# A change to a kernel

A Trainium2 kernel in Tile for eight cores. Each change is traced through the code before it is run; then its result is given, and at the end why.

## The inputs

From the reference program:

~~~python
kernel_name = 'mk_macaron_d1_jaxref_r8_b7d470'
_drawn_inputs = setup_float32
def setup_float32(seed: int=0):
    np.random.seed(seed)
    _w = jnp.asarray
    def _L0_attn_setup():
        import jax, jax.numpy as jnp
        import numpy as np
        B, T, C = (4, 512, 128)
        H = 16
        D = C // H
        W_SCALE = 0.02
        key = jax.random.key(0)
        ks = jax.random.split(key, 9)
        inp = {'x': jax.random.normal(ks[0], (B, T, C), dtype=jnp.float32)}
        for i, nm in enumerate(['q', 'k', 'v', 'o']):
            inp[f'W{nm}'] = jax.random.normal(ks[1 + i], (C, C), dtype=jnp.float32) * W_SCALE
            inp[f'b{nm}'] = jnp.zeros((C,), dtype=jnp.float32)
        return inp
    _L0_attn_in = _L0_attn_setup()
    def _L0_ffn_setup():
        import jax, jax.numpy as jnp
        import numpy as np
        E = 8
        K = 2
        CAP_FACTOR = 1.0
        key = jax.random.key(0)
        k0, k1, k2, k3 = jax.random.split(key, 4)
        B, S, M, H = (4, 256, 128, 512)
        x = jax.random.normal(k0, (B, S, M), jnp.float32)
        wg = jax.random.normal(k1, (M, E), jnp.float32) * 0.02
        w1 = jax.random.normal(k2, (E, M, H), jnp.float32) * 0.02
        b1 = jnp.zeros((E, H), jnp.float32)
        w2 = jax.random.normal(k3, (E, H, M), jnp.float32) * 0.02
        b2 = jnp.zeros((E, M), jnp.float32)
        return {'x': x, 'wg': wg, 'w1': w1, 'b1': b1, 'w2': w2, 'b2': b2}
    _L0_ffn_in = _L0_ffn_setup()
    _d = {'L0_attn_x': _L0_attn_in['x'], 'L0_attn_Wq': _L0_attn_in['Wq'], 'L0_attn_bq': _L0_attn_in['bq'], 'L0_attn_Wk': _L0_attn_in['Wk'], 'L0_attn_bk': _L0_attn_in['bk'], 'L0_attn_Wv': _L0_attn_in['Wv'], 'L0_attn_bv': _L0_attn_in['bv'], 'L0_attn_Wo': _L0_attn_in['Wo'], 'L0_attn_bo': _L0_attn_in['bo'], 'L0_ffn_wg': _L0_ffn_in['wg'], 'L0_ffn_w1': _L0_ffn_in['w1'], 'L0_ffn_b1': _L0_ffn_in['b1'], 'L0_ffn_w2': _L0_ffn_in['w2'], 'L0_ffn_b2': _L0_ffn_in['b2']}
    _x0 = _d['L0_attn_x']
    _d['L0_attn_x'] = jax.random.normal(jax.random.fold_in(jax.random.key(0), 1), (8, 512, 128), dtype=_x0.dtype)
    del _x0
    return _d
def setup_float32(seed=0):
    import zlib
    import numpy as np
    out = dict(_drawn_inputs(seed))
    spreads = {'L0_attn_bq': (0.0, 2.0),
     'L0_attn_bk': (0.0, 2.0),
     'L0_attn_bv': (0.0, 0.369),
     'L0_attn_bo': (0.0, 0.1),
     'L0_ffn_b1': (0.0, 0.381),
     'L0_ffn_b2': (0.0, 0.1)}
    factors = {'L0_attn_Wq': 37.826, 'L0_attn_Wk': 23.844, 'L0_attn_Wv': 8.0}
    for name, (base, spread) in spreads.items():
        noise = np.random.default_rng([zlib.crc32(name.encode()), seed]).standard_normal(out[name].shape)
        drawn = base * np.exp(spread * noise) if base else spread * noise
        out[name] = jnp.asarray(drawn.astype(out[name].dtype))
    for name, factor in factors.items():
        out[name] = (out[name] * factor).astype(out[name].dtype)
    return out
def setup_inputs():
    return {k: jnp.asarray(v).astype(jnp.bfloat16) for k, v in setup_float32(0).items()}
~~~

## The kernel

This version passes the check below.

~~~python
import ml_dtypes
import numpy as np
import concourse.bass as bass
from concourse import mybir
from concourse.kernels.custom_comms.mesh import tile_mesh_allgather_device
BF = mybir.dt.bfloat16
F32 = mybir.dt.float32
ALU = mybir.AluOpType
ACTF = mybir.ActivationFunctionType
AX = mybir.AxisListType
GROUPS = [list(range(8))]
CAP = 1024.0
def input_shard_spec():
    return {"L0_attn_x": (("core_a", "core_b", "hbm"), None, None)}
def bc(ap, axis, n):
    a = ap.unsqueeze(axis)
    shape = list(a.shape)
    shape[axis] = n
    return a.to_broadcast(shape)
def kernel(tc, ins, outs):
    nc = tc.nc
    x, out = ins["L0_attn_x"], outs[0]
    p = np.arange(128)
    ident = np.eye(128)
    lstr = (p[:, None] < p[None, :]).astype(np.float64)
    blk16 = ((p[:, None] // 8) == np.arange(16)[None, :]).astype(np.float64)
    bmask = ((p[:, None] // 8) == (p[None, :] // 8)).astype(np.float64)
    fold = np.eye(128)
    fold[127, :] = -1.0
    fold[:, 127] = 0.0
    ctab = nc.inline_tensor(
        np.concatenate([ident, fold, lstr, bmask, blk16], 1).astype(ml_dtypes.bfloat16), name="ctab"
    )
    lt = np.zeros((8, 8, 128), np.float32)
    for me in range(8):
        lt[me, :me, :] = 1.0
    ltab = nc.inline_tensor(lt.astype(ml_dtypes.bfloat16), name="ltab")
    with (
        tc.sbuf_pool(name="const", bufs=1) as cp,
        tc.sbuf_pool(name="work", bufs=1) as wp,
        tc.sbuf_pool(name="hp", bufs=8) as hp,
        tc.sbuf_pool(name="xgp", bufs=3) as xgp,
        tc.psum_pool(name="pu", bufs=2) as pu,
        tc.psum_pool(name="py", bufs=1) as py,
        tc.psum_pool(name="pm", bufs=3) as pm,
    ):
        x_bf = cp.tile([128, 4, 128], BF, name="x_bf")
        xr = x[:, :, :].rearrange("b (p j) c -> p (b j) c", p=128)
        ct = cp.tile([128, 528], BF, name="ct")
        wg = cp.tile([128, 8], BF, name="wg")
        w1r = cp.tile([128, 8, 512], BF, name="w1r")
        w1 = cp.tile([128, 8, 512], BF, name="w1")
        w2 = cp.tile([128, 8, 4, 128], BF, name="w2")
        wraw = cp.tile([128, 4, 128], BF, name="wraw")
        w1v = ins["L0_ffn_w1"][:, :, :].rearrange("e c h -> c e h")
        w2v = ins["L0_ffn_w2"][:, :, :].rearrange("e (p k) c -> p e k c", k=4)
        nc.sync.dma_start(out=x_bf[:, 0:2, :], in_=xr[:, 0:2, :])
        nc.scalar.dma_start(out=x_bf[:, 2:4, :], in_=xr[:, 2:4, :])
        nc.sync.dma_start(out=ct[:], in_=ctab[:, :])
        nc.scalar.dma_start(out=wg[:], in_=ins["L0_ffn_wg"][:, :])
        nc.scalar.preload_act_table_set("natural_log_exp_and_others")
        for i in range(4):
            e = slice(2 * i, 2 * i + 2)
            nc.sync.dma_start(out=w1r[:, e, :], in_=w1v[:, e, :])
        idn, fld, lst, bm, b16 = ct[:, 0:128], ct[:, 128:256], ct[:, 256:384], ct[:, 384:512], ct[:, 512:528]
        pid = nc.gpsimd.partition_id()
        lme = cp.tile([8, 128], BF, name="lme")
        nc.gpsimd.dma_start(out=lme[:], in_=ltab[bass.ds(pid, 1), :, :].rearrange("o r p -> (o r) p"))
        b2s = cp.tile([8, 128], BF, name="b2s")
        nc.sync.dma_start(out=w1[127:128, :, :], in_=ins["L0_ffn_b1"][:, :].unsqueeze(0))
        nc.sync.dma_start(out=b2s[:], in_=ins["L0_ffn_b2"][:, :])
        nc.sync.dma_start(out=w2[:, 0:2, :, :], in_=w2v[:, 0:2, :, :])
        bkv = cp.tile([2, 256], BF, name="bkv")
        nc.gpsimd.memset(bkv[:, 0:128], 1.0)
        nc.gpsimd.memset(bkv[:, 128:256], 0.0)
        bq2 = cp.tile([2, 128], BF, name="bq2")
        nc.gpsimd.memset(bq2[:], 1.0)
        bo = cp.tile([1, 128], BF, name="bo")
        hold = cp.tile([1, 32], BF, name="hold")
        def late_loads(cnt):
            nc.sync.dma_start(out=hold[:], in_=cnt)
            nc.sync.dma_start(out=w2[:, 2:4, :, :], in_=w2v[:, 2:4, :, :])
            nc.sync.dma_start(out=w2[:, 4:8, :, :], in_=w2v[:, 4:8, :, :])
            for i, n in enumerate("qkvo"):
                nc.sync.dma_start(out=wraw[:, i, :], in_=ins["L0_attn_W" + n][:, :])
            nc.sync.dma_start(out=bkv[0:1, 0:128], in_=ins["L0_attn_bk"][:].unsqueeze(0))
            nc.sync.dma_start(out=bkv[0:1, 128:256], in_=ins["L0_attn_bv"][:].unsqueeze(0))
            nc.sync.dma_start(out=bq2[0:1, :], in_=ins["L0_attn_bq"][:].unsqueeze(0))
            nc.sync.dma_start(out=bo[:], in_=ins["L0_attn_bo"][:].unsqueeze(0))
        junk = cp.tile([128, 512], BF, name="junk")
        nc.vector.memset(junk[:], 1.0)
        one2 = cp.tile([2, 512], BF, name="one2")
        nc.vector.memset(one2[:], 1.0)
        onec = cp.tile([128, 1], BF, name="onec")
        nc.vector.memset(onec[:], 1.0)
        one8 = cp.tile([8, 128], BF, name="one8")
        nc.vector.memset(one8[:], 1.0)
        epsr = cp.tile([1, 8], BF, name="epsr")
        for e in range(8):
            nc.vector.memset(epsr[:, e : e + 1], -1e-7 * e)
        e127 = cp.tile([1, 128], BF, name="e127")
        nc.vector.memset(e127[:], 0.0)
        nc.vector.memset(e127[:, 127:128], 1.0)
        epst = cp.tile([128, 1], F32, name="epst")
        nc.vector.memset(epst[:], 1e-5)
        neg1 = cp.tile([128, 1], F32, name="neg1")
        nc.vector.memset(neg1[:], -1.0)
        H0, H1 = slice(0, 2), slice(2, 4)
        xnf = []
        for i in range(2):
            t = wp.tile([128, 4, 128], BF, name="xnf%d" % i)
            nc.gpsimd.memset(t[:, :, 127:128], 1.0)
            xnf.append(t)
        class Norm:
            def __init__(self, xin, xn, tg, ncol):
                self.xin, self.xn, self.tg, self.ncol = xin, xn, tg, ncol
                self.st = wp.tile([128, 4, 6], F32, name="st" + tg)
                self.mv = wp.tile([128, 4, 2], F32, name="mv" + tg)
                self.lg = wp.tile([128, 4], F32, name="lg" + tg)
                self.rs = wp.tile([128, 4], F32, name="rs" + tg)
                self.xt = wp.tile([128, 4, 128], BF, name="xt" + tg)
            def stats(self, js):
                for j in range(js.start, js.stop):
                    nc.vector.bn_stats(self.st[:, j, :], self.xin[:, j, :])
                for j in range(js.start, js.stop):
                    nc.vector.bn_aggr(self.mv[:, j, :], self.st[:, j, :])
                nc.scalar.activation(self.lg[:, js], self.mv[:, js, 1], ACTF.Ln, bias=epst[:])
                nc.scalar.activation(self.rs[:, js], self.lg[:, js], ACTF.Exp, scale=-0.5)
            def apply(self, js, copy=None):
                n = js.stop - js.start
                tp = pm.tile([128, n, 128], BF, name="tp", tag="m")
                for j in range(js.start, js.stop):
                    nc.vector.tensor_scalar(
                        self.xn[:, j, 0 : self.ncol], self.xin[:, j, 0 : self.ncol],
                        self.mv[:, j, 0:1], self.rs[:, j : j + 1], ALU.subtract, ALU.mult,
                    )
                    nc.tensor.transpose(tp[:, j - js.start, :], self.xn[:, j, :], idn)
                nc.vector.tensor_copy(self.xt[:, js, :], tp[:])
        NE = 3
        DVE_RELU = {(4, 1), (5, 1), (6, 1), (7, 1)}
        class Ffn:
            def __init__(self, xin, nrm, tg, res):
                self.xin, self.xt, self.tg, self.res = xin, nrm.xt, tg, res
                self.w1k = w1[:].rearrange("c e (p k) -> c e k p", k=4)
                self.hs = [None] * 8
                self.xg = {}
                self.mx = wp.tile([128, 4, 8], F32, name="mx" + tg)
                self.acc = wp.tile([128, 4, 128], F32, name="acc" + tg)
                self.lps = None
                self.xflat = self.xt[:].rearrange("c j t -> c (j t)")
            def logits(self, js):
                if self.lps is None:
                    self.lps = pm.tile([128, 4, 8], F32, name="lps" + self.tg, tag="m")
                for j in range(js.start, js.stop):
                    nc.tensor.matmul(self.lps[:, j, :], lhsT=self.xt[:, j, :], rhs=wgf[:, 0:8], start=True, stop=False)
                    nc.tensor.matmul(self.lps[:, j, :], lhsT=self.xt[:, j, :], rhs=wgf[:, 8:16], start=False, stop=True)
                for j in range(js.start, js.stop):
                    nc.vector.max(self.mx[:, j, :], self.lps[:, j, :])
            def counts(self):
                tg, mx = self.tg, self.mx
                M = wp.tile([128, 4, 2, 8], BF, name="M" + tg)
                self.M = M
                nc.vector.tensor_tensor(M[:], bc(self.lps[:], 2, 2), bc(mx[:, :, 0:2], 3, 8), ALU.is_equal)
                Mf = M[:].rearrange("p j k e -> p j (k e)")
                self.Mf = Mf
                cps = pm.tile([1, 2, 16], F32, name="cps", tag="m")
                for i in range(2):
                    nc.tensor.matmul(cps[:], lhsT=onec[:], rhs=Mf[:, 2 * i : 2 * i + 2, :], start=(i == 0), stop=(i == 1))
                cnt = wp.tile([1, 32], BF, name="cnt" + tg)
                nc.vector.tensor_copy(cnt[:], cps[:].rearrange("p i f -> p (i f)"))
                every = wp.tile([8, 32], BF, name="every" + tg)
                self.every, self.cnt = every, cnt
                with tc.collective(replica_groups=GROUPS, shared_outs=[every[:]], sems=1) as cc:
                    (recv,) = cc.sems
                    inc = cc.remote_dma_broadcast_einops(
                        every[:], cnt[:], remote_sem=recv, repeat="R p f -> S (R p) f"
                    )
                    cc.wait_inc(recv, inc, acquire=[every[:]])
            def weights(self):
                tg, mx = self.tg, self.mx
                g = wp.tile([128, 4, 2], F32, name="g" + tg)
                d = wp.tile([128, 4], F32, name="d" + tg)
                ex = wp.tile([128, 4], F32, name="ex" + tg)
                nc.vector.tensor_tensor(d[:], mx[:, :, 1], mx[:, :, 0], ALU.subtract)
                nc.scalar.activation(ex[:], d[:], ACTF.Exp)
                nc.vector.tensor_scalar(d[:], ex[:], 1.0, 2.0, ALU.add, ALU.mult)
                nc.vector.reciprocal(g[:, :, 0], d[:])
                nc.vector.tensor_tensor(g[:, :, 1], g[:, :, 0], ex[:], ALU.mult)
                self.MG = wp.tile([128, 4, 2, 8], F32, name="MG" + tg)
                nc.vector.tensor_tensor(self.MG[:], self.M[:], bc(g[:], 3, 8), ALU.mult)
            def positions(self):
                Mf = self.Mf
                self.pos = pm.tile([128, 4, 16], F32, name="pos", tag="m")
                for j in range(4):
                    nc.tensor.matmul(self.pos[:], lhsT=lst, rhs=bc(Mf[:, j, :], 1, 4), start=(j == 0), stop=False)
                for j in range(3):
                    nc.tensor.matmul(self.pos[:, j + 1 : 4, :], lhsT=idn, rhs=bc(Mf[:, j, :], 1, 3 - j), start=False, stop=False)
            def gates(self):
                tg, every, pos = self.tg, self.every, self.pos
                for i in range(2):
                    nc.tensor.matmul(pos[:], lhsT=lme[:], rhs=bc(every[:, 16 * i : 16 * i + 16], 1, 4), start=False, stop=False)
                    nc.tensor.matmul(
                        pos[:, :, 8:16], lhsT=one8[:], rhs=bc(every[:, 16 * i : 16 * i + 8], 1, 4), start=False, stop=(i == 1)
                    )
                V = wp.tile([128, 4, 16], F32, name="V" + tg)
                nc.vector.scalar_tensor_tensor(
                    V[:], pos[:], CAP, self.MG[:].rearrange("p j k e -> p j (k e)"), ALU.is_lt, ALU.mult
                )
                self.Gb = wp.tile([128, 4, 8], BF, name="Gb" + tg)
                nc.vector.tensor_tensor(self.Gb[:], V[:, :, 0:8], V[:, :, 8:16], ALU.add)
                self.G = wp.tile([128, 4, 8], F32, name="G" + tg)
                nc.vector.tensor_tensor(self.G[:], V[:, :, 0:8], V[:, :, 8:16], ALU.add)
            def gate_rows(self):
                gtp = pm.tile([8, 4, 128], F32, name="gtp", tag="m")
                for j in range(4):
                    nc.tensor.matmul(gtp[:, j, :], lhsT=self.Gb[:, j, :], rhs=idn, start=True, stop=True)
                self.gt = wp.tile([8, 4, 128], BF, name="gt" + self.tg)
                nc.vector.tensor_copy(self.gt[:], gtp[:])
            def gated(self, e):
                gb = pm.tile([128, 4, 128], F32, name="gb", tag="m")
                for j in range(4):
                    nc.tensor.matmul(
                        gb[:, j, :], lhsT=self.Gb[:, j, e : e + 1].to_broadcast([128, 128]), rhs=idn, start=True, stop=True
                    )
                xg = xgp.tile([128, 4, 128], BF, name="xg", tag="xg")
                nc.vector.tensor_tensor(xg[:], gb[:], self.xt[:], ALU.mult)
                self.xg[e] = xg[:].rearrange("c j t -> c (j t)")
            def up(self, e, a):
                if a == 0:
                    self.hs[e] = hp.tile([128, 4, 512], BF, name="h", tag="h")
                ps = pu.tile([128, 2, 512], F32, name="ups", tag="u")
                for i in range(2):
                    nc.tensor.matmul(
                        ps[:, i, :], lhsT=self.w1k[:, e, 2 * a + i, :], rhs=self.xg.get(e, self.xflat), start=True, stop=True
                    )
                h = self.hs[e][:, 2 * a : 2 * a + 2, :]
                if (e, a) in DVE_RELU:
                    nc.vector.tensor_scalar(h, ps[:], 0.0, None, ALU.max)
                else:
                    nc.scalar.activation(h, ps[:], ACTF.Relu)
            def down(self, o, e, j, start, stop):
                for k in range(4):
                    nc.tensor.matmul(
                        o, lhsT=self.hs[e][:, k, 128 * j : 128 * j + 128], rhs=w2[:, e, k, :],
                        start=start and k == 0, stop=stop and k == 3,
                    )
            def early_down(self, e, j):
                if j == 0:
                    self.yp = pm.tile([128, 4, 128], F32, name="yp", tag="m")
                self.down(self.yp[:, j, :], e, j, True, True)
                if j == 3:
                    for i in range(4):
                        nc.vector.scalar_tensor_tensor(
                            self.acc[:, i, :], self.yp[:, i, :], self.G[:, i, e : e + 1],
                            (self.xin if e == 0 else self.acc)[:, i, :], ALU.mult, ALU.add,
                        )
            def add(self, js, y):
                nc.vector.tensor_tensor(self.res[:, js, :], y, self.acc[:, js, :], ALU.add)
            def run(self, after01, after2, after3, extra=lambda u: None):
                todo = []
                def fill(u, n):
                    while todo and n > 0 and todo[0][0] <= u:
                        _, k, fn = todo.pop(0)
                        fn()
                        n -= k
                yt = {}
                def acc_down(y, e, j, start, stop):
                    def fn():
                        if y not in yt:
                            if y == "A":
                                yt[y] = py.tile([128, 2, 128], F32, name="yA", tag="y")
                            else:
                                yt[y] = pm.tile([128, 1, 128], F32, name="y" + y, tag="m")
                        jj = j if y == "A" else 0
                        if start:
                            nc.tensor.matmul(yt[y][:, jj, :], lhsT=self.gt[:, j, :], rhs=b2s[:], start=(jj == 0), stop=False)
                        self.down(yt[y][:, jj, :], e, j, False, stop)
                    return fn
                for u in range(16):
                    e, a = u // 2, u % 2
                    self.up(e, a)
                    extra(u)
                    if u == 0:
                        self.weights()
                    if u == 1:
                        self.positions()
                    if u == 2:
                        self.gates()
                        self.gated(3)
                    if u >= 5 and a == 0 and e + 2 < 8:
                        self.gated(e + 2)
                    if u == 5:
                        self.gated(4)
                    if u == 8:
                        self.gate_rows()
                    if a == 1:
                        if e < NE:
                            for j in range(4):
                                todo.append((u + 2, 4, (lambda e=e, j=j: self.early_down(e, j))))
                        elif e < 7:
                            for j in range(2):
                                todo.append((u + 2, 4, acc_down("A", e, j, e == NE, False)))
                    if u >= 3:
                        fill(u, 8)
                fill(99, 999)
                for e in range(NE, 7):
                    acc_down("C", e, 2, e == NE, False)()
                for e in range(NE, NE + 2):
                    acc_down("D", e, 3, e == NE, False)()
                for j in range(2):
                    acc_down("A", 7, j, False, j == 1)()
                self.add(H0, yt["A"][:])
                after01()
                acc_down("C", 7, 2, False, True)()
                self.add(slice(2, 3), yt["C"][:])
                for e in range(NE + 2, 8):
                    acc_down("D", e, 3, False, e == 7)()
                after2()
                self.add(slice(3, 4), yt["D"][:])
                after3()
        ENG = {mybir.EngineType.SP, mybir.EngineType.PE, mybir.EngineType.Activation, mybir.EngineType.DVE}
        with tc.manual_schedule(engines=ENG):
            def keep_warm(n):
                warm = py.tile([128, 512], F32, name="warm", tag="y")
                for i in range(n):
                    nc.tensor.matmul(warm[:], lhsT=junk[:, 0:128], rhs=junk[:], start=True, stop=True)
            keep_warm(6)
            n1 = Norm(x_bf, xnf[0], "1", 127)
            n1.stats(H0)
            n1.stats(H1)
            wgp = pm.tile([128, 8], F32, name="wgp", tag="m")
            nc.tensor.matmul(wgp[:], lhsT=e127[:], rhs=epsr[:], start=True, stop=False)
            nc.tensor.matmul(wgp[:], lhsT=fld, rhs=wg[:], start=False, stop=True)
            wgf = cp.tile([128, 16], BF, name="wgf")
            x1 = wp.tile([128, 4, 128], F32, name="x1")
            f1 = Ffn(x_bf, n1, "1", x1)
            def fold_w1(e, on_act):
                wps = pm.tile([128, 512], F32, name="wps", tag="m")
                nc.tensor.matmul(wps[:], lhsT=fld, rhs=w1r[:, e, :], start=True, stop=True)
                if on_act:
                    nc.scalar.activation(w1[0:127, e, :], wps[0:127, :], ACTF.Copy)
                else:
                    nc.vector.tensor_copy(w1[0:127, e, :], wps[0:127, :])
            n1.apply(H0)
            nc.vector.tensor_copy(wgf[:, 0:8], wgp[:])
            nc.vector.tensor_tensor(wgf[:, 8:16], wgp[:], wgf[:, 0:8], ALU.subtract)
            n1.apply(H1)
            fold_w1(0, True)
            fold_w1(1, True)
            f1.logits(H0)
            f1.logits(H1)
            f1.counts()
            late_loads(f1.cnt[:])
            fold_w1(2, True)
            keep_warm(4)
            def fold_rest(u):
                if u == 0:
                    fold_w1(3, False)
                if u == 1:
                    fold_w1(4, False)
                if u in (4, 5, 6):
                    fold_w1(u + 1, True)
            xn2 = wp.tile([128, 4, 128], BF, name="xn2")
            n2 = Norm(x1, xn2, "2", 128)
            xt2 = n2.xt
            fq = wp.tile([128, 512], BF, name="fq")
            eq = wp.tile([128, 512], F32, name="eq")
            rq = wp.tile([128, 512], F32, name="rq")
            fk = wp.tile([128, 4, 128], BF, name="fk")
            ek = wp.tile([128, 4, 128], F32, name="ek")
            rk = wp.tile([128, 4, 128], F32, name="rk")
            vv = wp.tile([128, 4, 144], BF, name="vv")
            nc.gpsimd.memset(vv[:, :, 128:144], 1.0)
            wt = cp.tile([128, 4, 128], BF, name="wt")
            def prep_attn():
                wps = pm.tile([128, 4, 128], BF, name="wtp", tag="m")
                for i in range(4):
                    nc.tensor.transpose(wps[:, i, :], wraw[:, i, :], idn)
                nc.scalar.activation(wt[:], wps[:], ACTF.Copy)
            kq = {}
            def project(js):
                n = js.stop - js.start
                kps = pu.tile([128, n, 256], F32, name="kps", tag="u")
                for i in range(n):
                    j = js.start + i
                    nc.tensor.matmul(kps[:, i, :], lhsT=one2[:, 0:128], rhs=bkv[:], start=True, stop=False)
                    nc.tensor.matmul(kps[:, i, :], lhsT=xt2[:, j, :], rhs=wt[:, 1:3, :].rearrange("c w o -> c (w o)"), start=False, stop=True)
                qps = pm.tile([128, 128 * n], F32, name="qps", tag="m")
                nc.tensor.matmul(qps[:], lhsT=bq2[:], rhs=one2[:, 0 : 128 * n], start=True, stop=False)
                nc.tensor.matmul(qps[:], lhsT=wt[:, 0, :], rhs=xt2[:, js, :].rearrange("c j t -> c (j t)"), start=False, stop=True)
                kq[js.start] = kps, qps
            def phi1(js):
                kps, qps = kq[js.start]
                ts = slice(128 * js.start, 128 * js.stop)
                nc.vector.tensor_scalar(rk[:, js, :], kps[:, :, 0:128], 1.0, None, ALU.min)
                nc.scalar.activation(ek[:, js, :], rk[:, js, :], ACTF.Exp, bias=neg1[:])
            def phi2(js):
                kps, qps = kq[js.start]
                ts = slice(128 * js.start, 128 * js.stop)
                nc.scalar.activation(vv[:, js, 0:128], kps[:, :, 128:256], ACTF.Copy)
                nc.vector.tensor_tensor(fk[:, js, :], ek[:, js, :], kps[:, :, 0:128], ALU.max)
                nc.scalar.activation(rq[:, ts], qps[:], ACTF.Relu, bias=1.0, scale=-1.0)
                nc.scalar.activation(eq[:, ts], rq[:, ts], ACTF.Exp, scale=-1.0)
            def phi3(js):
                kps, qps = kq[js.start]
                ts = slice(128 * js.start, 128 * js.stop)
                nc.vector.tensor_tensor(fq[:, ts], eq[:, ts], qps[:], ALU.max)
            def f1_a01():
                n2.stats(H0)
                prep_attn()
            def f1_a2():
                n2.stats(slice(2, 3))
                n2.apply(H0)
            def f1_a3():
                n2.stats(slice(3, 4))
                project(H0)
                phi1(H0)
                n2.apply(H1)
                phi2(H0)
                keep_warm(4)
                project(H1)
                phi1(H1)
                phi3(H0)
                phi2(H1)
            f1.run(f1_a01, f1_a2, f1_a3, fold_rest)
            kv = pm.tile([128, 144], F32, name="kv", tag="m")
            keep_warm(4)
            for j in range(4):
                nc.tensor.matmul(kv[:], lhsT=fk[:, j, :], rhs=vv[:, j, :], start=(j == 0), stop=(j == 3))
            kvm = wp.tile([128, 144], BF, name="kvm")
            nc.vector.tensor_tensor(kvm[:], kv[:], ct[:, 384:528], ALU.mult)
            phi3(H1)
            keep_warm(2)
            o = wp.tile([128, 4, 128], BF, name="o")
            den = wp.tile([128, 4, 16], F32, name="den")
            rden = wp.tile([128, 4, 16], F32, name="rden")
            ot = wp.tile([128, 4, 128], BF, name="ot")
            x2 = wp.tile([128, 4, 128], F32, name="x2")
            n3 = Norm(x2, xnf[1], "3", 127)
            x3 = wp.tile([128, 4, 128], BF, name="x3")
            f2 = Ffn(x2, n3, "3", x3)
            nps, aps = {}, {}
            for js in (H0, H1):
                nps[js.start] = pu.tile([128, 2, 144], F32, name="nps", tag="u")
                for i in range(2):
                    j = js.start + i
                    nc.tensor.matmul(nps[js.start][:, i, :], lhsT=fq[:, 128 * j : 128 * j + 128], rhs=kvm[:], start=True, stop=True)
            keep_warm(4)
            otps = {}
            for js in (H0, H1):
                np_ = nps[js.start]
                nc.vector.tensor_scalar(den[:, js, :], np_[:, :, 128:144], 1e-6, None, ALU.max)
                nc.vector.reciprocal(rden[:, js, :], den[:, js, :])
                nc.vector.tensor_tensor(
                    o[:, js, :].rearrange("p j (h e) -> p j h e", h=16),
                    np_[:, :, 0:128].rearrange("p j (h e) -> p j h e", h=16),
                    bc(rden[:, js, :], 3, 8),
                    ALU.mult,
                )
                otp = pm.tile([128, 2, 128], BF, name="otp", tag="m")
                for i in range(2):
                    j = js.start + i
                    nc.tensor.transpose(otp[:, i, :], o[:, j, :], idn)
                nc.scalar.activation(ot[:, js, :], otp[:], ACTF.Copy)
                keep_warm(2)
                ap_ = pm.tile([128, 2, 128], F32, name="aps", tag="m")
                aps[js.start] = ap_
                for i in range(2):
                    j = js.start + i
                    nc.tensor.matmul(ap_[:, i, :], lhsT=one2[0:1, 0:128], rhs=bo[:], start=True, stop=False)
                    nc.tensor.matmul(ap_[:, i, :], lhsT=ot[:, j, :], rhs=wt[:, 3, :], start=False, stop=True)
            keep_warm(4)
            for js in (H0, H1):
                nc.vector.tensor_tensor(x2[:, js, :], aps[js.start][:], x1[:, js, :], ALU.add)
                n3.stats(js)
            keep_warm(4)
            n3.apply(H0)
            n3.apply(H1)
            f2.logits(H0)
            keep_warm(2)
            f2.logits(H1)
            f2.counts()
            keep_warm(2)
            f2.run(lambda: None, lambda: None, lambda: None)
        every = cp.tile([128, 8, 512], BF, name="gath")
        tile_mesh_allgather_device(
            tc, every[:], x3[:].rearrange("p j c -> p (j c)"), "R p f -> S p R f", replica_groups=GROUPS
        )
        nc.sync.dma_start(out=out[:, :, :].rearrange("r (p j) c -> p r (j c)", p=128), in_=every[:])
~~~

## The check

Each version is built for the chip and then run in the instruction-level simulator with its race detector on. The run must end, and the outputs must be finite and agree with the reference within bounds. A version can fail by a data race, a semaphore race, a deadlock, NaN or inf, wrong values, a read of memory that it has not written, or a refusal by the build. The simulator fills memory that was never written with NaN and refuses most reads of bytes that still belong to an earlier tile. Tile gives a tile its slot at its first write; tiles of one tag take their slots in the order in which the code first writes them, while other ready work may be reordered; a deadlock over slots is found when the kernel is built.

## Change 1, to the kernel above

~~~diff
--- before.py
+++ after.py
@@ -38,11 +38,11 @@
     with (
         tc.sbuf_pool(name="const", bufs=1) as cp,
         tc.sbuf_pool(name="work", bufs=1) as wp,
-        tc.sbuf_pool(name="hp", bufs=8) as hp,
-        tc.sbuf_pool(name="xgp", bufs=3) as xgp,
+        tc.sbuf_pool(name="hp", bufs=5) as hp,
+        tc.sbuf_pool(name="prp", bufs=4) as prp,
         tc.psum_pool(name="pu", bufs=2) as pu,
-        tc.psum_pool(name="py", bufs=1) as py,
-        tc.psum_pool(name="pm", bufs=3) as pm,
+        tc.psum_pool(name="py", bufs=2) as py,
+        tc.psum_pool(name="pm", bufs=2) as pm,
     ):
         x_bf = cp.tile([128, 4, 128], BF, name="x_bf")
         xr = x[:, :, :].rearrange("b (p j) c -> p (b j) c", p=128)
@@ -126,28 +126,34 @@
                     nc.vector.bn_aggr(self.mv[:, j, :], self.st[:, j, :])
                 nc.scalar.activation(self.lg[:, js], self.mv[:, js, 1], ACTF.Ln, bias=epst[:])
                 nc.scalar.activation(self.rs[:, js], self.lg[:, js], ACTF.Exp, scale=-0.5)
-            def apply(self, js, copy=None):
-                n = js.stop - js.start
-                tp = pm.tile([128, n, 128], BF, name="tp", tag="m")
+            def normalise(self, js):
                 for j in range(js.start, js.stop):
                     nc.vector.tensor_scalar(
                         self.xn[:, j, 0 : self.ncol], self.xin[:, j, 0 : self.ncol],
                         self.mv[:, j, 0:1], self.rs[:, j : j + 1], ALU.subtract, ALU.mult,
                     )
+            def transpose(self, js, on_act=False):
+                n = js.stop - js.start
+                tp = pm.tile([128, n, 128], BF, name="tp", tag="m")
+                for j in range(js.start, js.stop):
                     nc.tensor.transpose(tp[:, j - js.start, :], self.xn[:, j, :], idn)
-                nc.vector.tensor_copy(self.xt[:, js, :], tp[:])
-        NE = 3
-        DVE_RELU = {(4, 1), (5, 1), (6, 1), (7, 1)}
+                if on_act:
+                    nc.scalar.activation(self.xt[:, js, :], tp[:], ACTF.Copy)
+                else:
+                    nc.vector.tensor_copy(self.xt[:, js, :], tp[:])
+            def apply(self, js, on_act=False):
+                self.normalise(js)
+                self.transpose(js, on_act)
         class Ffn:
-            def __init__(self, xin, nrm, tg, res):
+            def __init__(self, xin, nrm, tg, res, dve_relu):
                 self.xin, self.xt, self.tg, self.res = xin, nrm.xt, tg, res
                 self.w1k = w1[:].rearrange("c e (p k) -> c e k p", k=4)
-                self.hs = [None] * 8
-                self.xg = {}
+                self.hs = {}
+                self.dve_relu = dve_relu
+                self.ys = {}
                 self.mx = wp.tile([128, 4, 8], F32, name="mx" + tg)
                 self.acc = wp.tile([128, 4, 128], F32, name="acc" + tg)
                 self.lps = None
-                self.xflat = self.xt[:].rearrange("c j t -> c (j t)")
             def logits(self, js):
                 if self.lps is None:
                     self.lps = pm.tile([128, 4, 8], F32, name="lps" + self.tg, tag="m")
@@ -206,124 +212,89 @@
                 nc.vector.scalar_tensor_tensor(
                     V[:], pos[:], CAP, self.MG[:].rearrange("p j k e -> p j (k e)"), ALU.is_lt, ALU.mult
                 )
+                self.G = wp.tile([128, 4, 8], F32, name="G" + tg)
+                nc.vector.tensor_tensor(self.G[:], V[:, :, 0:8], V[:, :, 8:16], ALU.add)
                 self.Gb = wp.tile([128, 4, 8], BF, name="Gb" + tg)
                 nc.vector.tensor_tensor(self.Gb[:], V[:, :, 0:8], V[:, :, 8:16], ALU.add)
-                self.G = wp.tile([128, 4, 8], F32, name="G" + tg)
-                nc.vector.tensor_tensor(self.G[:], V[:, :, 0:8], V[:, :, 8:16], ALU.add)
-            def gate_rows(self):
+            def bias2(self):
                 gtp = pm.tile([8, 4, 128], F32, name="gtp", tag="m")
                 for j in range(4):
                     nc.tensor.matmul(gtp[:, j, :], lhsT=self.Gb[:, j, :], rhs=idn, start=True, stop=True)
-                self.gt = wp.tile([8, 4, 128], BF, name="gt" + self.tg)
-                nc.vector.tensor_copy(self.gt[:], gtp[:])
-            def gated(self, e):
-                gb = pm.tile([128, 4, 128], F32, name="gb", tag="m")
+                gt = wp.tile([8, 4, 128], BF, name="gt" + self.tg)
+                nc.scalar.activation(gt[:], gtp[:], ACTF.Copy)
+                bps = pm.tile([128, 4, 128], F32, name="bps", tag="m")
                 for j in range(4):
-                    nc.tensor.matmul(
-                        gb[:, j, :], lhsT=self.Gb[:, j, e : e + 1].to_broadcast([128, 128]), rhs=idn, start=True, stop=True
-                    )
-                xg = xgp.tile([128, 4, 128], BF, name="xg", tag="xg")
-                nc.vector.tensor_tensor(xg[:], gb[:], self.xt[:], ALU.mult)
-                self.xg[e] = xg[:].rearrange("c j t -> c (j t)")
-            def up(self, e, a):
-                if a == 0:
-                    self.hs[e] = hp.tile([128, 4, 512], BF, name="h", tag="h")
-                ps = pu.tile([128, 2, 512], F32, name="ups", tag="u")
-                for i in range(2):
-                    nc.tensor.matmul(
-                        ps[:, i, :], lhsT=self.w1k[:, e, 2 * a + i, :], rhs=self.xg.get(e, self.xflat), start=True, stop=True
-                    )
-                h = self.hs[e][:, 2 * a : 2 * a + 2, :]
-                if (e, a) in DVE_RELU:
-                    nc.vector.tensor_scalar(h, ps[:], 0.0, None, ALU.max)
+                    nc.tensor.matmul(bps[:, j, :], lhsT=gt[:, j, :], rhs=b2s[:], start=True, stop=True)
+                nc.vector.tensor_tensor(self.acc[:], bps[:], self.xin[:], ALU.add)
+            def up(self, u):
+                hf, e = u // 8, u % 8
+                h = hp.tile([128, 4, 256], BF, name="h", tag="h")
+                self.hs[u] = h
+                ps = pu.tile([128, 4, 256], F32, name="ups", tag="u")
+                rhs = self.xt[:, 2 * hf : 2 * hf + 2, :].rearrange("c j t -> c (j t)")
+                for k in range(4):
+                    nc.tensor.matmul(ps[:, k, :], lhsT=self.w1k[:, e, k, :], rhs=rhs, start=True, stop=True)
+                if u == 15:
+                    nc.scalar.activation(h[:, 0:2, :], ps[:, 0:2, :], ACTF.Relu)
+                    nc.vector.tensor_scalar(h[:, 2:4, :], ps[:, 2:4, :], 0.0, None, ALU.max)
+                elif u in self.dve_relu:
+                    nc.vector.tensor_scalar(h[:], ps[:], 0.0, None, ALU.max)
                 else:
-                    nc.scalar.activation(h, ps[:], ACTF.Relu)
-            def down(self, o, e, j, start, stop):
-                for k in range(4):
-                    nc.tensor.matmul(
-                        o, lhsT=self.hs[e][:, k, 128 * j : 128 * j + 128], rhs=w2[:, e, k, :],
-                        start=start and k == 0, stop=stop and k == 3,
-                    )
-            def early_down(self, e, j):
-                if j == 0:
-                    self.yp = pm.tile([128, 4, 128], F32, name="yp", tag="m")
-                self.down(self.yp[:, j, :], e, j, True, True)
-                if j == 3:
-                    for i in range(4):
+                    nc.scalar.activation(h[:], ps[:], ACTF.Relu)
+            def down(self, u):
+                hf, e = u // 8, u % 8
+                y = py.tile([128, 2, 128], F32, name="y", tag="y")
+                self.ys[u] = y
+                for j in range(2):
+                    for k in range(4):
+                        nc.tensor.matmul(
+                            y[:, j, :], lhsT=self.hs[u][:, k, 128 * j : 128 * j + 128], rhs=w2[:, e, k, :],
+                            start=(k == 0), stop=(k == 3),
+                        )
+            def combine(self, u):
+                hf, e = u // 8, u % 8
+                js = slice(2 * hf, 2 * hf + 2)
+                y = self.ys[u]
+                if e == 7:
+                    for i in range(2):
+                        j = 2 * hf + i
                         nc.vector.scalar_tensor_tensor(
-                            self.acc[:, i, :], self.yp[:, i, :], self.G[:, i, e : e + 1],
-                            (self.xin if e == 0 else self.acc)[:, i, :], ALU.mult, ALU.add,
+                            self.res[:, j, :], y[:, i, :], self.G[:, j, e : e + 1], self.acc[:, j, :], ALU.mult, ALU.add
                         )
-            def add(self, js, y):
-                nc.vector.tensor_tensor(self.res[:, js, :], y, self.acc[:, js, :], ALU.add)
-            def run(self, after01, after2, after3, extra=lambda u: None):
-                todo = []
-                def fill(u, n):
-                    while todo and n > 0 and todo[0][0] <= u:
-                        _, k, fn = todo.pop(0)
-                        fn()
-                        n -= k
-                yt = {}
-                def acc_down(y, e, j, start, stop):
-                    def fn():
-                        if y not in yt:
-                            if y == "A":
-                                yt[y] = py.tile([128, 2, 128], F32, name="yA", tag="y")
-                            else:
-                                yt[y] = pm.tile([128, 1, 128], F32, name="y" + y, tag="m")
-                        jj = j if y == "A" else 0
-                        if start:
-                            nc.tensor.matmul(yt[y][:, jj, :], lhsT=self.gt[:, j, :], rhs=b2s[:], start=(jj == 0), stop=False)
-                        self.down(yt[y][:, jj, :], e, j, False, stop)
-                    return fn
+                else:
+                    pr = prp.tile([128, 2, 128], F32, name="pr", tag="pr")
+                    nc.vector.tensor_tensor(pr[:], y[:], bc(self.G[:, js, e], 2, 128), ALU.mult)
+                    nc.gpsimd.tensor_tensor(self.acc[:, js, :], self.acc[:, js, :], pr[:], ALU.add)
+            def run(self, hook):
                 for u in range(16):
-                    e, a = u // 2, u % 2
-                    self.up(e, a)
-                    extra(u)
-                    if u == 0:
+                    if u != 0:
+                        self.up(u)
+                    hook(u, 0)
+                    if u == 1:
                         self.weights()
-                    if u == 1:
                         self.positions()
                     if u == 2:
                         self.gates()
-                        self.gated(3)
-                    if u >= 5 and a == 0 and e + 2 < 8:
-                        self.gated(e + 2)
-                    if u == 5:
-                        self.gated(4)
-                    if u == 8:
-                        self.gate_rows()
-                    if a == 1:
-                        if e < NE:
-                            for j in range(4):
-                                todo.append((u + 2, 4, (lambda e=e, j=j: self.early_down(e, j))))
-                        elif e < 7:
-                            for j in range(2):
-                                todo.append((u + 2, 4, acc_down("A", e, j, e == NE, False)))
-                    if u >= 3:
-                        fill(u, 8)
-                fill(99, 999)
-                for e in range(NE, 7):
-                    acc_down("C", e, 2, e == NE, False)()
-                for e in range(NE, NE + 2):
-                    acc_down("D", e, 3, e == NE, False)()
-                for j in range(2):
-                    acc_down("A", 7, j, False, j == 1)()
-                self.add(H0, yt["A"][:])
-                after01()
-                acc_down("C", 7, 2, False, True)()
-                self.add(slice(2, 3), yt["C"][:])
-                for e in range(NE + 2, 8):
-                    acc_down("D", e, 3, False, e == 7)()
-                after2()
-                self.add(slice(3, 4), yt["D"][:])
-                after3()
+                    if u >= 2:
+                        self.down(u - 2)
+                        self.combine(u - 2)
+                    if u == 3:
+                        self.bias2()
+                    hook(u, 1)
+                for u in (14, 15):
+                    self.down(u)
+                    self.combine(u)
+                    hook(u + 2, 1)
         ENG = {mybir.EngineType.SP, mybir.EngineType.PE, mybir.EngineType.Activation, mybir.EngineType.DVE}
         with tc.manual_schedule(engines=ENG):
             def keep_warm(n):
                 warm = py.tile([128, 512], F32, name="warm", tag="y")
                 for i in range(n):
                     nc.tensor.matmul(warm[:], lhsT=junk[:, 0:128], rhs=junk[:], start=True, stop=True)
+            def tick_over(n):
+                warm = py.tile([128, 512], F32, name="warm", tag="y")
+                for i in range(n):
+                    nc.tensor.matmul(warm[:, 0:128], lhsT=junk[:, 0:128], rhs=junk[:, 0:128], start=True, stop=True)
             keep_warm(6)
             n1 = Norm(x_bf, xnf[0], "1", 127)
             n1.stats(H0)
@@ -331,9 +302,10 @@
             wgp = pm.tile([128, 8], F32, name="wgp", tag="m")
             nc.tensor.matmul(wgp[:], lhsT=e127[:], rhs=epsr[:], start=True, stop=False)
             nc.tensor.matmul(wgp[:], lhsT=fld, rhs=wg[:], start=False, stop=True)
+            tick_over(2)
             wgf = cp.tile([128, 16], BF, name="wgf")
             x1 = wp.tile([128, 4, 128], F32, name="x1")
-            f1 = Ffn(x_bf, n1, "1", x1)
+            f1 = Ffn(x_bf, n1, "1", x1, (10, 12, 14))
             def fold_w1(e, on_act):
                 wps = pm.tile([128, 512], F32, name="wps", tag="m")
                 nc.tensor.matmul(wps[:], lhsT=fld, rhs=w1r[:, e, :], start=True, stop=True)
@@ -341,25 +313,25 @@
                     nc.scalar.activation(w1[0:127, e, :], wps[0:127, :], ACTF.Copy)
                 else:
                     nc.vector.tensor_copy(w1[0:127, e, :], wps[0:127, :])
-            n1.apply(H0)
+            n1.normalise(H0)
+            n1.normalise(H1)
             nc.vector.tensor_copy(wgf[:, 0:8], wgp[:])
             nc.vector.tensor_tensor(wgf[:, 8:16], wgp[:], wgf[:, 0:8], ALU.subtract)
-            n1.apply(H1)
+            n1.transpose(H0, True)
+            tick_over(2)
+            n1.transpose(H1)
+            f1.logits(H0)
             fold_w1(0, True)
-            fold_w1(1, True)
-            f1.logits(H0)
             f1.logits(H1)
+            f1.up(0)
             f1.counts()
             late_loads(f1.cnt[:])
-            fold_w1(2, True)
-            keep_warm(4)
+            fold_w1(1, False)
             def fold_rest(u):
                 if u == 0:
-                    fold_w1(3, False)
-                if u == 1:
-                    fold_w1(4, False)
-                if u in (4, 5, 6):
-                    fold_w1(u + 1, True)
+                    fold_w1(2, False)
+                if 1 <= u <= 5:
+                    fold_w1(u + 2, False)
             xn2 = wp.tile([128, 4, 128], BF, name="xn2")
             n2 = Norm(x1, xn2, "2", 128)
             xt2 = n2.xt
@@ -405,26 +377,34 @@
                 kps, qps = kq[js.start]
                 ts = slice(128 * js.start, 128 * js.stop)
                 nc.vector.tensor_tensor(fq[:, ts], eq[:, ts], qps[:], ALU.max)
-            def f1_a01():
-                n2.stats(H0)
-                prep_attn()
-            def f1_a2():
-                n2.stats(slice(2, 3))
-                n2.apply(H0)
-            def f1_a3():
-                n2.stats(slice(3, 4))
-                project(H0)
-                phi1(H0)
-                n2.apply(H1)
-                phi2(H0)
-                keep_warm(4)
-                project(H1)
-                phi1(H1)
-                phi3(H0)
-                phi2(H1)
-            f1.run(f1_a01, f1_a2, f1_a3, fold_rest)
+            def hook1(u, ph):
+                if ph == 0:
+                    fold_rest(u)
+                    return
+                if u == 9:
+                    n2.stats(H0)
+                    prep_attn()
+                if u == 10:
+                    n2.normalise(H0)
+                if u == 11:
+                    n2.transpose(H0)
+                    project(H0)
+                if u == 12:
+                    phi1(H0)
+                if u == 13:
+                    phi2(H0)
+                if u == 14:
+                    phi3(H0)
+            f1.run(hook1)
+            n2.stats(H1)
+            keep_warm(4)
+            n2.apply(H1)
+            keep_warm(2)
+            project(H1)
+            phi1(H1)
+            phi2(H1)
+            keep_warm(4)
             kv = pm.tile([128, 144], F32, name="kv", tag="m")
-            keep_warm(4)
             for j in range(4):
                 nc.tensor.matmul(kv[:], lhsT=fk[:, j, :], rhs=vv[:, j, :], start=(j == 0), stop=(j == 3))
             kvm = wp.tile([128, 144], BF, name="kvm")
@@ -438,7 +418,7 @@
             x2 = wp.tile([128, 4, 128], F32, name="x2")
             n3 = Norm(x2, xnf[1], "3", 127)
             x3 = wp.tile([128, 4, 128], BF, name="x3")
-            f2 = Ffn(x2, n3, "3", x3)
+            f2 = Ffn(x2, n3, "3", x3, (4, 7, 10, 12, 14))
             nps, aps = {}, {}
             for js in (H0, H1):
                 nps[js.start] = pu.tile([128, 2, 144], F32, name="nps", tag="u")
@@ -475,13 +455,12 @@
                 n3.stats(js)
             keep_warm(4)
             n3.apply(H0)
+            f2.logits(H0)
+            f2.up(0)
             n3.apply(H1)
-            f2.logits(H0)
-            keep_warm(2)
             f2.logits(H1)
             f2.counts()
-            keep_warm(2)
-            f2.run(lambda: None, lambda: None, lambda: None)
+            f2.run(lambda u, ph: None)
         every = cp.tile([128, 8, 512], BF, name="gath")
         tile_mesh_allgather_device(
             tc, every[:], x3[:].rearrange("p j c -> p (j c)"), "R p f -> S p R f", replica_groups=GROUPS
~~~

### Trace

1. Hunks, in order.
 - Pools: `hp` 8 to 5 buffers, `xgp` gone, `prp` (4) new; PSUM `py` 1 to 2, `pm` 3 to 2, `pu` stays 2.
 - `Norm.apply` splits into `normalise` and `transpose`, with an ACT copy as an option.
 - `Ffn.__init__`: `hs` and `ys` become dicts, `dve_relu` is an argument, `xflat` and `xg` go.
 - `gates`: `G` and `Gb` swap order. `gate_rows` becomes `bias2`, which writes all of `self.acc`.
 - `gated`, `early_down`, `add` and the old `run` go. New `up(u)`, `down(u)`, `combine(u)`, `run(hook)` work on half tokens, `hf = u // 8`, `e = u % 8`.
 - `tick_over` is new; the f1 prologue is reordered, with `f1.up(0)` before `counts`; folds 1 to 7 go to DVE.
 - `hook1` spreads the attention preparation over u = 9 to 14; the H1 part follows the run.
 - f2: `f2.up(0)` comes before `n3.apply(H1)`; its hook is empty.

2. PSUM space. `ups` is [128,4,256] F32, 4096 bytes per partition, two banks; two slots take four. `py` takes two, `pm` two. The sum is eight banks of 2 KiB, exactly the limit. `gtp`, `bps` and `wps` are each 2048 bytes, one bank. SBUF: `h` falls to 2 KiB × 5, `pr` is 1 KiB × 4, against 8 × 4 KiB and 3 × 1 KiB before, so SBUF use shrinks. Space closes.

3. Do the accumulation groups in `up` and `down` clear one another? In `up`, k = 0 and 1 share one bank, 2 and 3 the next, each a single `start=True, stop=True` matmul. In `down`, `start=(k == 0)` runs four matmuls for j = 0 to their stop before j = 1 starts in the same bank. The Trainium skill's PSUM page states that the first matmul's flag clears bits, not data, so the finished j = 0 sums survive. Closed by the loop nest, j outer and k inner.

4. `pm` with two slots, f1 prologue. `wgp` takes one; `tp` H0 the other; `tp` H1 needs one of the two free, and the readers of `wgp`, the two `wgf` instructions, stand before `n1.transpose(H0, True)` in the code. `lps` can take the slot of `tp` H0 after the ACT copy. `wps` of fold 0 can take the slot of `tp` H1 after its DVE copy. `cps` comes next: `lps` is read by `M` on DVE, fold 0's ACT copy stands ahead of the relu of `up(0)`. No circle. Fold 1, fold 2 and fold 3 each follow a copy earlier on DVE. At u = 1, `pos` takes a slot and keeps it until `V` at u = 2; fold 4 at u = 2 uses the other slot after fold 3's DVE copy. Both are free for fold 5 at u = 3, then `gtp` and `bps`. No deadlock there.

5. `pu` with `project(H0)` at u = 11. `kps` takes one of two slots and is read until `phi2(H0)` at u = 13, which stands behind `up(13)`'s ACT relu. Must `up(13)` wait for `kps`? `up(12)` takes the slot of `up(11)`, and unit 12 is in f1's `dve_relu`, so its slot frees on DVE with no need of ACT's later work. Slots come from a free pool, so `up(13)` can have that slot, and `phi2` then runs. A strict rotation would block, but nothing printed imposes one. `qps` holds one `pm` slot until `phi3(H0)` at u = 14; no other `pm` tile starts in between. Closes under free-pool allocation.

6. Weights order. `up(1)` reads `w1[:, 1]`, written by `fold_w1(1, False)` before `run`. Fold u + 2 at u = 1 to 5 writes experts 3 to 7, each ahead of `up(3)` to `up(7)`. Row 127 comes from the early DMA. `hs[u]` has five slots and is released by `down(u)` two units later. `up(0)` reads `xt[:, 0:2]`, written by `transpose(H0)`, and in f2 by `n3.apply(H0)`. Closes.

7. Operand legality. `nc.gpsimd.tensor_tensor(self.acc[:, js, :], self.acc[:, js, :], pr[:], ALU.add)` has only SBUF operands, so the rule that GpSimd has no PSUM access is kept. `bc(self.G[:, js, e], 2, 128)` is [128,2] widened to [128,2,128], the shape of `y` and `pr`. The DVE multiply has one PSUM input, `y`. Closes.

8. Who writes `self.acc` before its first read? The tile is made in `__init__` and nothing is written into it there. The old kernel's first write took `self.xin` as input for e = 0, so no read preceded it. The new code has two writers: `combine`, which reads `acc` as well, and `bias2`, `nc.vector.tensor_tensor(self.acc[:], bps[:], self.xin[:], ALU.add)`, which only writes it.

9. Run by hand. u = 0: no up, the hook folds. u = 1: `up(1)`, `weights`, `positions`. u = 2: `up(2)`, `gates`, then `if u >= 2` gives `down(0)` and `combine(0)`. Unit 0 has e = 0, not 7, so the else branch runs: `pr` is written, then GpSimd reads `acc[:, 0:2, :]`. u = 3: `down(1)`, `combine(1)`, and only then `if u == 3: self.bias2()`. So GpSimd's read in `combine(0)` stands in the code ahead of every other write to that tile.

10. Can reordering save it? GpSimd is not in `ENG`, so its work may move, but Tile takes dependencies from the order of the accesses in the code. `bias2` writes bytes that `combine(0)` and `combine(1)` read and write earlier, so it is made to wait for both. The add therefore meets bytes nobody has written. `wp` has one buffer and `acc1` its own name, so no earlier instruction under that name supplies them.

11. What follows if the run went on? `bias2` overwrites all of `acc`, so the NaN is wiped and the contributions of experts 0 and 1 for tokens of H0 are lost. The output would then be finite and wrong. Unit 2 onward adds properly, and unit 7 and unit 15 write `res` from `acc`. The unwritten read comes earlier than either effect, and f2 has the same order.

12. Remaining places. `n2.stats(H0)` at u = 9 follows `combine(7)` in the same trip, so `x1` H0 is written first. `n2.stats(H1)` follows units 14 and 15. `gt` is copied by ACT after `up(3)`'s relu, with PE waiting for it. `tick_over` writes `warm[:, 0:128]` with no reader, as `keep_warm` does.

13. Weighing. The read of `acc` in `combine(0)` ahead of `bias2` happens on every schedule. The `pu` slot question in step 5 is only possible. The forecast is a failure at the first GpSimd accumulate, as a read of memory never written; NaN reported on the way is the near alternative, and lost expert terms the one behind it.

Verdict before the run: it reads memory that it has not written, or goes out of bounds (chance of passing: 3 in 100).

### Result

The version read memory that it had not written, or went out of bounds.

~~~text
concourse.bass_interp.WorkerFailure: Worker process crashed during simulation: 1 (exit code 1), 2 (exit code 1), 3 (exit code 1), 4 (exit code 1), 5 (exit code 1), 6 (exit code 1), 7 (exit code 1), 8 (exit code 1)
Worker 1 raised RuntimeError: Attempt to read data for sbuf tensor acc1_209 (id: 37) accessed memory that's uninitialized
(The other workers' errors are in this exception's `raised`, and on stderr.)
~~~

## Trying a fix

Step 9 found it: `acc1_209` (id: 37) in worker 1's message is f1's `self.acc`, which the GpSimd add of `combine(0)` reads at u = 2, while `bias2` waits until u = 3. The repair tried here puts `bias2` after `gates` but before `combine(0)`; f2 shares `run`.

~~~diff
--- before.py
+++ after.py
@@ -276,9 +276,8 @@
                     if u == 2:
                         self.gates()
+                        self.bias2()
                     if u >= 2:
                         self.down(u - 2)
                         self.combine(u - 2)
-                    if u == 3:
-                        self.bias2()
                     hook(u, 1)
                 for u in (14, 15):
~~~

`bias2` now writes all of `acc` before any add, which also keeps experts 0 and 1. At u = 2 fold 4's copy and `V` stand earlier on DVE, so both `pm` slots come free for `gtp` and `bps`, and ACT's `gt` copy waits on neither. The PSUM total is unchanged. The main risk is a hidden slot circle: `kps` at u = 11 and `aps` over `otp` with two `pm` slots both rely on free-pool allocation. Chance of passing: 82 in 100.

The patched version passed the check.

The run confirms that with `bias2` straight after `gates` the build finds no slot deadlock and the outputs agree; the patched version was not run on a chip. It cures the fault and covers f2. It gives up the trip between `gates` and `bias2`: PE now meets `gtp` and `bps` before `down(0)`. "ACT's `gt` copy waits on neither" is false: `gt` copies `gtp`, made from `Gb`, which is computed from `V`. Nor does `aps` over `otp` rely on free-pool allocation: under a strict rotation the second `aps` would wait for the `x2` add of H0, and nothing ahead of that add on DVE needs the second `aps`.

## Why change 1 failed

The deciding rule is the check's own: a GpSimd add's read of memory never written is refused. Tile takes dependencies from the order of the accesses in the code, so a later `bias2` cannot serve an earlier add. The old kernel was protected because expert 0 took `self.xin` as the addend.

A chip would be harmed: by the code, the late `bias2` overwrites `acc`, dropping experts 0 and 1 for the H0 tokens (not run).

The trace in hindsight. The forecast was right. Steps 8 and 9 decided it: the new writers of `acc` listed, then u = 2 and u = 3 run by hand.

Step 5 rested on an assumption about free-pool allocation; the patched version keeps those lines and passed the build.

To carry over. When an accumulator's first update stops taking a separate addend and its initial value moves into another routine, run the loop's first trips by hand and check that the initialising write stands before the first accumulate.
